# A change to a kernel

A Trainium2 kernel in Tile for eight cores. Each change is traced through the code before it is run; then its result is given, and at the end why.

## The inputs

From the reference program:

~~~python
kernel_name = 'mk_seq_postln_d1_jaxref_r8_d602ba'
_drawn_inputs = setup_float32
def setup_float32(seed: int=0):
    np.random.seed(seed)
    _w = jnp.asarray
    def _L0_attn_setup():
        import jax, jax.numpy as jnp
        import numpy as np
        DIM = 128
        N_HEADS = 16
        B, T = (2, 256)
        key = jax.random.key(0)
        ks = jax.random.split(key, 9)
        s = 1.0 / np.sqrt(DIM)
        return {'x': jax.random.normal(ks[0], (B, T, DIM), dtype=jnp.float32), 'Wq': jax.random.normal(ks[1], (DIM, DIM), dtype=jnp.float32) * s, 'bq': jnp.zeros((DIM,), dtype=jnp.float32), 'Wk': jax.random.normal(ks[2], (DIM, DIM), dtype=jnp.float32) * s, 'bk': jnp.zeros((DIM,), dtype=jnp.float32), 'Wv': jax.random.normal(ks[3], (DIM, DIM), dtype=jnp.float32) * s, 'bv': jnp.zeros((DIM,), dtype=jnp.float32), 'Wo': jax.random.normal(ks[4], (DIM, DIM), dtype=jnp.float32) * s, 'bo': jnp.zeros((DIM,), dtype=jnp.float32)}
    _L0_attn_in = _L0_attn_setup()
    def _L0_ffn_setup():
        import jax, jax.numpy as jnp
        import numpy as np
        B, S, D, E, F = (2, 128, 128, 14, 256)
        key = jax.random.key(0)
        k0, k1, k2, k3 = jax.random.split(key, 4)
        h = jax.random.normal(k0, (B, S, D), jnp.float32)
        gate_w = jax.random.normal(k1, (E, D), jnp.float32) * 0.02
        w1 = jax.random.normal(k2, (E, D, F), jnp.float32) * (1.0 / np.sqrt(D).astype(np.float32))
        b1 = jnp.zeros((E, F), jnp.float32)
        w2 = jax.random.normal(k3, (E, F, D), jnp.float32) * (1.0 / np.sqrt(F).astype(np.float32))
        b2 = jnp.zeros((E, D), jnp.float32)
        return {'h': h, 'gate_w': gate_w, 'w1': w1, 'b1': b1, 'w2': w2, 'b2': b2}
    _L0_ffn_in = _L0_ffn_setup()
    _d = {'L0_attn_x': _L0_attn_in['x'], 'L0_attn_Wq': _L0_attn_in['Wq'], 'L0_attn_bq': _L0_attn_in['bq'], 'L0_attn_Wk': _L0_attn_in['Wk'], 'L0_attn_bk': _L0_attn_in['bk'], 'L0_attn_Wv': _L0_attn_in['Wv'], 'L0_attn_bv': _L0_attn_in['bv'], 'L0_attn_Wo': _L0_attn_in['Wo'], 'L0_attn_bo': _L0_attn_in['bo'], 'L0_ffn_gate_w': _L0_ffn_in['gate_w'], 'L0_ffn_w1': _L0_ffn_in['w1'], 'L0_ffn_b1': _L0_ffn_in['b1'], 'L0_ffn_w2': _L0_ffn_in['w2'], 'L0_ffn_b2': _L0_ffn_in['b2']}
    _x0 = _d['L0_attn_x']
    _d['L0_attn_x'] = jax.random.normal(jax.random.fold_in(jax.random.key(0), 1), (8, 512, 128), dtype=_x0.dtype)
    del _x0
    return _d
def setup_float32(seed=0):
    import zlib
    import numpy as np
    out = dict(_drawn_inputs(seed))
    spreads = {'L0_attn_bq': (0.0, 0.63),
     'L0_attn_bk': (0.0, 0.8),
     'L0_attn_bv': (0.0, 0.1),
     'L0_attn_bo': (0.0, 0.1),
     'L0_ffn_b1': (0.0, 0.348),
     'L0_ffn_b2': (0.0, 0.1)}
    factors = {}
    for name, (base, spread) in spreads.items():
        noise = np.random.default_rng([zlib.crc32(name.encode()), seed]).standard_normal(out[name].shape)
        drawn = base * np.exp(spread * noise) if base else spread * noise
        out[name] = jnp.asarray(drawn.astype(out[name].dtype))
    for name, factor in factors.items():
        out[name] = (out[name] * factor).astype(out[name].dtype)
    return out
def setup_inputs():
    return {k: jnp.asarray(v).astype(jnp.bfloat16) for k, v in setup_float32(0).items()}
~~~

## The kernel

This version passes the check below.

~~~python
import math
import concourse.bass as bass
import concourse.tile as tile
import concourse.replica_groups as rg
from concourse import mybir
F32 = mybir.dt.float32
BF = mybir.dt.bfloat16
U32 = mybir.dt.uint32
I32 = mybir.dt.int32
ALU = mybir.AluOpType
ACTF = mybir.ActivationFunctionType
AX = mybir.AxisListType
PSUM = bass.MemoryType.PSUM
ENG = mybir.EngineType
D = 128
T = 512
H = 16
E = 14
F = 256
CQ = 20.0
CK = 8.5
SAFE = 1.0e31
SCALE = 1.0 / math.sqrt(float(D))
EPS = 1e-5
def input_shard_spec():
    return {"L0_attn_x": (("core_a", "core_b", "hbm"), None, None)}
def kernel(tc, ins, outs):
    nc = tc.nc
    out = outs[0]
    x_d = ins["L0_attn_x"]
    with (
        tc.tile_pool(name="const", bufs=1) as cp,
        tc.tile_pool(name="work", bufs=2) as wp,
        tc.tile_pool(name="pt", bufs=6) as ppool,
        tc.tile_pool(name="big", bufs=2, space=PSUM) as big,
        tc.tile_pool(name="small", bufs=2, space=PSUM) as small,
        tc.tile_pool(name="accp", bufs=2, space=PSUM) as accp,
        tc.tile_pool(name="dp", bufs=3, space=bass.MemoryType.DRAM) as dp,
        tc.tile_pool(name="hgp", bufs=7) as hgp,
    ):
        def c(shape, dt, name):
            return cp.tile(shape, dt, name=name)
        xq = c([128, 4, D], BF, "xq")
        wn = c([128, 4, D], BF, "wn")
        brow = c([128, 2, D], BF, "brow")
        xn = c([128, 4, D], BF, "xn")
        gn = c([128, D], BF, "gn")
        b2n = c([128, D], BF, "b2n")
        w1 = c([128, E, F], BF, "w1")
        w1l = c([128, E, F], BF, "w1l")
        w2 = c([128, E, 2, D], BF, "w2")
        bpad = c([128, 2, 2, 8, 16], BF, "bpad")
        wz = c([128, 512], BF, "wz")
        onesq = c([128, 128], BF, "onesq")
        warm = c([1, 2], F32, "warm")
        ident = c([128, 128], BF, "ident")
        wqp = c([128, 2, 2, 8, 16], BF, "wqp")
        hmask = c([128, 8, 128], BF, "hmask")
        va = c([128, 4, H, 9], BF, "va")
        mhalf = c([128, 1], F32, "mhalf")
        econ = c([128, 1], F32, "econ")
        epsc = c([128, 1], F32, "epsc")
        iota = c([128, E], F32, "iota")
        kT = c([128, 2, T], BF, "kT")
        qT = c([128, 2, T], BF, "qT")
        Qm = c([128, 4, H, 128], BF, "Qm")
        xT = c([128, 4, 128], BF, "xT")
        xTf = xT[:].rearrange("p b t -> p (b t)")
        wT = c([128, 2, 128], BF, "wT")
        gT = c([128, E], BF, "gT")
        bqk = c([128, 2], F32, "bqk")
        x1T = c([128, 2, 4, 128], BF, "x1T")
        x1 = c([128, 4, 128], F32, "x1")
        hl = c([128, 2, 4, 128], BF, "hl")
        wTt = c([128, 4, 128], BF, "wTt")
        web = c([128, 2, 128], BF, "web")
        wb = c([128, 3, E, 128], BF, "wb")
        wb3 = c([128, E, 128], BF, "wb3")
        good = c([1, 1], F32, "good")
        chk = c([128, 4, H], F32, "chk")
        ind = c([128, 2, 2, 1024], BF, "ind")
        goods = c([1, 8, 1], F32, "goods")
        least = c([1, 1], I32, "least")
        def load():
            nc.vector.memset(warm[:], 0.0)
            nc.vector.memset(bpad[:], 0.0)
            nc.vector.memset(bpad[0:1, 1, :, :, 8:10], 1.0)
            nc.vector.memset(bpad[0:1, 1, :, :, 10:14], 8.0)
            nc.vector.memset(bpad[0:1, 0, :, :, 10:14], -17.75)
            nc.gpsimd.memset(wz[:], 0.0)
            nc.gpsimd.memset(gn[:], 0.0)
            nc.gpsimd.memset(b2n[:], 0.0)
            nc.vector.memset(brow[:], 0.0)
            nc.scalar.activation(warm[:, 1:2], warm[:, 0:1], ACTF.Exp)
            sy = nc.sync
            sy.dma_start(out=xq[:], in_=x_d[0].rearrange("(p b) d -> p b d", b=4))
            sy.dma_start(out=wn[:, 1], in_=ins["L0_attn_Wk"][:, :])
            sy.dma_start(out=wn[:, 0], in_=ins["L0_attn_Wq"][:, :])
            for t, nm in enumerate(("L0_attn_bq", "L0_attn_bk")):
                sy.dma_start(out=bpad[0:1, t].rearrange("o g h i -> o (g h) i")[:, :, 0:8],
                             in_=ins[nm][:].rearrange("(o a i) -> o a i", o=1, i=8))
            sy.dma_start(out=wn[:, 2], in_=ins["L0_attn_Wv"][:, :])
            sy.dma_start(out=wn[:, 3], in_=ins["L0_attn_Wo"][:, :])
            sy.dma_start(out=brow[0:1, 0], in_=ins["L0_attn_bv"][:].unsqueeze(0))
            sy.dma_start(out=gn[0:E], in_=ins["L0_ffn_gate_w"][:, :])
            sy.dma_start(out=brow[0:1, 1], in_=ins["L0_attn_bo"][:].unsqueeze(0))
            for sp in range(2):
                sy.dma_start(out=xn[sp * 64:(sp + 1) * 64],
                             in_=x_d[0].rearrange("(b a s) d -> s a b d", b=4, s=2)[sp])
            sy.dma_start(
                out=w1l[:],
                in_=ins["L0_ffn_w1"][:, D - 1, :].unsqueeze(0).to_broadcast([128, E, F]),
            )
            sy.dma_start(out=w1[0:127], in_=ins["L0_ffn_w1"][:, 0:127, :].rearrange("e d f -> d e f"))
            sy.dma_start(out=w1[127:128], in_=ins["L0_ffn_b1"][:, :].unsqueeze(0))
            sy.dma_start(out=b2n[0:E], in_=ins["L0_ffn_b2"][:, :])
            sy.dma_start(out=w2[:], in_=ins["L0_ffn_w2"][:, :, :].rearrange("e (f h) d -> f e h d", h=2))
            nc.gpsimd.memset(ident[:], 0.0)
            nc.gpsimd.affine_select(
                out=ident[:], in_=ident[:], pattern=[[-1, 128]], compare_op=ALU.not_equal,
                fill=1.0, base=0, channel_multiplier=1)
            nc.vector.memset(wqp[:], 0.0)
            nc.vector.memset(onesq[:], 1.0)
            nc.vector.memset(hmask[:], 1.0)
            nc.gpsimd.affine_select(
                out=hmask[:], in_=hmask[:], pattern=[[-16, 8], [0, 128]], compare_op=ALU.is_ge,
                fill=0.0, base=0, channel_multiplier=1)
            nc.gpsimd.affine_select(
                out=hmask[:], in_=hmask[:], pattern=[[16, 8], [0, 128]], compare_op=ALU.is_ge,
                fill=0.0, base=15, channel_multiplier=-1)
            nc.vector.memset(va[:], 1.0)
            nc.vector.memset(epsc[:], EPS)
        tiles = [(0, 0, 0), (0, 0, 1), (1, 1, 0), (1, 0, 0), (1, 1, 1), (1, 0, 1)]
        for qb in (2, 3):
            for kb in ([0, 2, 1], [0, 3, 1, 2])[qb - 2]:
                for g in range(2):
                    tiles.append((qb, kb, g))
        sc, pt, av, nav = {}, {}, {}, {}
        def S(i):
            qb, kb, g = tiles[i]
            sc[i] = big.tile([128, 2, 512], F32, tag="b", name="sc")
            for hh in range(2):
                nc.tensor.matmul(
                    sc[i][:, hh], lhsT=kT[:, g, kb * 128:(kb + 1) * 128],
                    rhs=Qm[:, qb, g * 8 + hh * 4:g * 8 + hh * 4 + 4].rearrange("p h t -> p (h t)"),
                    start=True, stop=True)
        def X(i):
            qb, kb, g = tiles[i]
            pt[i] = ppool.tile([128, 8, 128], BF, tag="pt", name="pt")
            nc.scalar.activation(pt[i][:].rearrange("p h t -> p (h t)"),
                                 sc[i][:].rearrange("p a t -> p (a t)"), ACTF.Exp, scale=SCALE)
            if kb == qb:
                pv = pt[i][:].rearrange("p h (s a) -> p h s a", s=2)
                nc.gpsimd.affine_select(
                    out=pv, in_=pv, pattern=[[0, 8], [1, 2], [2, 64]], compare_op=ALU.is_ge,
                    fill=0.0, base=0, channel_multiplier=-1)
        def A(i):
            qb, kb, g = tiles[i]
            first = qb not in av
            nav[qb] = nav.get(qb, 0) + 1
            last = nav[qb] == 2 * qb + 2
            if first:
                av[qb] = accp.tile([128, H, 9], F32, tag="a", name=f"av{qb}")
            for h in range(8):
                nc.tensor.matmul(
                    av[qb][:, g * 8 + h], lhsT=pt[i][:, h], rhs=va[:, kb, g * 8 + h],
                    start=first and h == 0, stop=last and h == 7, skip_group_check=True)
        def ln_rs(r, tag):
            st = wp.tile([128, 6], F32, tag="st", name="st")
            mv = wp.tile([128, 2], F32, tag="mv", name="mv")
            nc.vector.bn_stats(st[:], r)
            nc.vector.bn_aggr(mv[:], st[:])
            rs = wp.tile([128, 1], F32, tag="rs", name="rs")
            nc.vector.tensor_scalar(rs[:], mv[:, 1:2], EPS, None, op0=ALU.add)
            nc.gpsimd.tensor_tensor(rs[:], rs[:], mhalf[:], op=ALU.pow)
            return mv, rs
        muls = []
        def fill():
            if muls:
                mul(muls.pop(0))
        def post(b, gap=(1, 1, 4, 1, 4), a=None):
            guard = a is None
            a = av[b] if guard else a
            rc = wp.tile([128, H], F32, tag="rc", name="rc")
            nc.vector.reciprocal(rc[:], a[:, :, 8])
            if guard and b < 3:
                nc.vector.tensor_tensor(chk[:, b], a[:, :, 8], rc[:], op=ALU.max)
            an = wp.tile([128, H, 8], BF, tag="an", name="an")
            nc.vector.tensor_tensor(an[:], a[:, :, 0:8], rc[:].unsqueeze(2).to_broadcast([128, H, 8]),
                                    op=ALU.mult)
            if guard and b == 3:
                nc.vector.tensor_tensor(chk[:, b], a[:, :, 8], rc[:], op=ALU.max)
            for _ in range(gap[0]):
                yield
            pat = small.tile([128, 128], BF, tag="s", name="pat")
            nc.tensor.transpose(pat[:], an[:].rearrange("p h i -> p (h i)"), ident[:])
            aT = wp.tile([128, 128], BF, tag="aT", name="aT")
            nc.vector.tensor_copy(aT[:], pat[:])
            for _ in range(gap[1]):
                yield
            po = small.tile([128, 128], F32, tag="s", name="po")
            nc.tensor.matmul(po[:], lhsT=onesq[:], rhs=brow[:, 1], start=True, stop=False)
            nc.tensor.matmul(po[:], lhsT=aT[:], rhs=wT[:, 1], start=False, stop=True)
            r = wp.tile([128, 128], F32, tag="r", name="r")
            nc.vector.tensor_tensor(r[:], po[:], xn[:, b], op=ALU.add)
            mv, rs = ln_rs(r[:], "a")
            if guard:
                fill()
            yield
            late = nc.gpsimd if guard and b == 3 else nc.vector
            late.tensor_scalar(x1[:, b], r[:], mv[:, 0:1], rs[:], op0=ALU.subtract, op1=ALU.mult)
            nc.vector.tensor_scalar(hl[:, 0, b, 0:127], r[:, 0:127], mv[:, 0:1], rs[:],
                                    op0=ALU.subtract, op1=ALU.mult)
            late.tensor_tensor(hl[:, 1, b], x1[:, b], hl[:, 0, b], op=ALU.subtract)
            for _ in range(gap[2] - 1):
                yield
            pxt = small.tile([128, 2, 128], BF, tag="s", name="pxt")
            for s in range(2):
                nc.tensor.transpose(pxt[:, s], hl[:, s, b], ident[:])
            nc.vector.tensor_copy(x1T[:, :, b], pxt[:])
            for _ in range(gap[3]):
                yield
            pl = small.tile([128, E], F32, tag="s", name="pl")
            for s in range(2):
                nc.tensor.matmul(pl[:], lhsT=x1T[:, s, b], rhs=gT[:], start=(s == 0), stop=(s == 1))
            lgt = wp.tile([128, E], F32, tag="lg", name="lg")
            lg = lgt[:]
            nc.vector.tensor_copy(lg, pl[:])
            m8 = wp.tile([128, 8], F32, tag="m8", name="m8")
            i8 = wp.tile([128, 8], U32, tag="i8", name="i8")
            nc.vector.max(m8[:], lg)
            u = wp.tile([128, 1], F32, tag="u", name="u")
            nc.vector.tensor_tensor(u[:], m8[:, 1:2], m8[:, 0:1], op=ALU.subtract)
            nc.gpsimd.tensor_tensor(u[:], econ[:], u[:], op=ALU.pow)
            nc.vector.max_index(i8[:], m8[:], lg)
            ix = wp.tile([128, 2], F32, tag="ix", name="ix")
            nc.vector.tensor_copy(ix[:], i8[:, 0:2])
            if guard:
                fill()
            yield
            dn = wp.tile([128, 1], F32, tag="dn", name="dn")
            nc.vector.tensor_scalar(dn[:], u[:], 1.0, 1e-10, op0=ALU.add, op1=ALU.max)
            nc.vector.reciprocal(dn[:], dn[:])
            slow = guard and b == 3
            if guard and b == 2:
                fill()
            if slow:
                yield
            wt = wp.tile([128, 2, E], F32, tag="wt", name="wt")
            nc.vector.tensor_scalar(wt[:, 0], iota[:], ix[:, 1:2], u[:], op0=ALU.is_equal, op1=ALU.mult)
            if slow:
                yield
            nc.vector.scalar_tensor_tensor(out=wt[:, 1], in0=iota[:], scalar=ix[:, 0:1], in1=wt[:, 0],
                                           op0=ALU.is_equal, op1=ALU.add)
            if slow:
                yield
            nc.vector.tensor_scalar(web[:, b % 2, 0:E], wt[:, 1], dn[:], None, op0=ALU.mult)
            for _ in range(gap[4] - 1):
                yield
            pwt = small.tile([128, 128], BF, tag="s", name="pwt")
            nc.tensor.transpose(pwt[:], web[:, b % 2], ident[:])
            nc.vector.tensor_copy(wTt[:, b], pwt[:])
            if b < 3:
                wd = dp.tile([E, 128], BF, tag="wd", name="wd")
                nc.sync.dma_start(out=wd[:], in_=wTt[0:E, b])
                nc.sync.dma_start(out=wb[:, b], in_=wd[:].unsqueeze(0).to_broadcast([128, E, 128]))
            yield
        def check():
            red = wp.tile([128, 1], F32, tag="red", name="red")
            okb = wp.tile([128, 1], BF, tag="okb", name="okb")
            for t in range(2):
                for j, (lim, op) in enumerate(((CQ, ALU.is_ge), (-CQ, ALU.is_le)) if t == 0 else
                                              ((CK, ALU.is_ge), (-CK, ALU.is_le))):
                    nc.vector.tensor_scalar(ind[:, t, j], (qT, kT)[t][:].rearrange("p g n -> p (g n)"), lim, None,
                                            op0=op)
                yield
            pnw = accp.tile([128, 512], F32, tag="a", name="pn")
            pn = pnw[:, 0:1]
            nc.tensor.matmul(pnw[:], lhsT=wz[:, 0:128], rhs=wz[:], start=True, stop=True)
            yield
            for j in range(32):
                nc.tensor.matmul(pn, lhsT=ind[:, j // 16, j // 8 % 2, j % 8 * 128:j % 8 * 128 + 128],
                                 rhs=onesq[:, 0:1], start=(j == 0), stop=(j == 31))
            yield
            nc.vector.tensor_reduce(red[:], chk[:].rearrange("p b h -> p (b h)"), axis=AX.X, op=ALU.max)
            yield
            nc.vector.tensor_scalar(red[:], red[:], SAFE, None, op0=ALU.is_le)
            yield
            nc.vector.scalar_tensor_tensor(out=okb[:], in0=pn, scalar=0.5, in1=red[:],
                                           op0=ALU.is_lt, op1=ALU.mult)
            yield
            pc = small.tile([1, 1], F32, tag="s", name="pc")
            nc.tensor.matmul(pc[:], lhsT=okb[:], rhs=onesq[:, 0:1], start=True, stop=True)
            nc.vector.tensor_copy(good[:], pc[:])
            yield
        def redo():
            ctr = wp.tile([128, 128], BF, tag="ctr", name="ctr")
            cv = ctr[:].rearrange("p (s a) -> p s a", s=2)
            nc.gpsimd.memset(ctr[:], 0.0)
            nc.gpsimd.affine_select(out=cv, in_=cv, pattern=[[1, 2], [2, 64]], compare_op=ALU.is_ge,
                                    fill=-1.0e30, base=0, channel_multiplier=-1)
            L = wp.tile([128, 1024], BF, tag="L", name="L")
            nc.vector.memset(L[:], 0.0)
            for t in range(2):
                for g in range(2):
                    pq = small.tile([128, 512], F32, tag="s", name="pq")
                    nc.tensor.matmul(pq[:], lhsT=wqp[:, t, g].rearrange("p h i -> p (h i)"), rhs=xTf[:, :],
                                     start=True, stop=False, skip_group_check=True)
                    for b in range(4):
                        nc.tensor.matmul(pq[:, b * 128:b * 128 + 128],
                                         lhsT=bpad[:, t, g].rearrange("p h i -> p (h i)"), rhs=onesq[:],
                                         start=False, stop=(b == 3), skip_group_check=True)
                    if t == 1:
                        nc.vector.tensor_copy(kT[:, g], pq[:])
                        continue
                    nc.vector.tensor_copy(qT[:, g].rearrange("p (b s a) -> p b s a", s=2, a=64),
                                          pq[:].rearrange("p (b a s) -> p b s a", s=2, a=64))
                    for b in range(4):
                        nc.vector.tensor_tensor(
                            Qm[:, b, g * 8:g * 8 + 8],
                            qT[:, g, b * 128:b * 128 + 128].unsqueeze(1).to_broadcast([128, 8, 128]),
                            hmask[:], op=ALU.mult)
            for qb in range(4):
                m = wp.tile([128, H], F32, tag="m", name="m")
                w = (qb + 1) * 128
                for h in range(H):
                    sp = small.tile([128, 512], F32, tag="s", name="sp")
                    nc.tensor.matmul(sp[:, 0:w], lhsT=Qm[:, qb, h], rhs=kT[:, h // 8, 0:w],
                                     start=True, stop=False, skip_group_check=True)
                    nc.tensor.matmul(sp[:, w - 128:w], lhsT=ctr[:], rhs=ident[:],
                                     start=False, stop=True, skip_group_check=True)
                    nc.vector.tensor_reduce(m[:, h:h + 1], sp[:, 0:w], axis=AX.X, op=ALU.max)
                nc.vector.tensor_scalar(m[:], m[:], -1.0, None, op0=ALU.mult)
                for g in range(2):
                    mg = m[:, g * 8:g * 8 + 8]
                    nc.vector.tensor_copy(L[:, 8:1024:144], mg)
                    nc.vector.tensor_tensor(L[:, 9:1024:144], mg, L[:, 8:1024:144], op=ALU.subtract)
                    for hh in range(2):
                        z = small.tile([128, 4, 128], F32, tag="s", name="z")
                        for i in range(4):
                            hl_ = hh * 4 + i
                            nc.tensor.matmul(z[:, i], lhsT=L[:, hl_ * 128:hl_ * 128 + 128], rhs=ident[:],
                                             start=(i == 0), stop=(i == 3), skip_group_check=True)
                        q = Qm[:, qb, g * 8 + hh * 4:g * 8 + hh * 4 + 4]
                        nc.vector.tensor_tensor(q, q, z[:], op=ALU.add)
                ra = accp.tile([128, H, 9], F32, tag="a", name="ra")
                for kb in range(qb + 1):
                    for g in range(2):
                        p_ = ppool.tile([128, 8, 128], BF, tag="pt", name="p_")
                        for hh in range(2):
                            s_ = small.tile([128, 512], F32, tag="s", name="s_")
                            nc.tensor.matmul(
                                s_[:], lhsT=kT[:, g, kb * 128:(kb + 1) * 128],
                                rhs=Qm[:, qb, g * 8 + hh * 4:g * 8 + hh * 4 + 4].rearrange("p h t -> p (h t)"),
                                start=True, stop=True)
                            nc.scalar.activation(p_[:, hh * 4:hh * 4 + 4].rearrange("p h t -> p (h t)"), s_[:],
                                                 ACTF.Exp, scale=SCALE)
                        if kb == qb:
                            pv = p_[:].rearrange("p h (s a) -> p h s a", s=2)
                            nc.gpsimd.affine_select(
                                out=pv, in_=pv, pattern=[[0, 8], [1, 2], [2, 64]], compare_op=ALU.is_ge,
                                fill=0.0, base=0, channel_multiplier=-1)
                        for h in range(8):
                            nc.tensor.matmul(
                                ra[:, g * 8 + h], lhsT=p_[:, h], rhs=va[:, kb, g * 8 + h],
                                start=(kb == 0 and g == 0 and h == 0), stop=(kb == qb and g == 1 and h == 7),
                                skip_group_check=True)
                yield qb, ra
        with tc.manual_schedule(engines={ENG.PE, ENG.Activation, ENG.SP, ENG.Pool}):
            load()
            psx = big.tile([128, 4, 128], BF, tag="b", name="psx")
            pwarm = accp.tile([128, 512], F32, tag="a", name="pwarm")
            def dummy(w):
                nc.tensor.matmul(pwarm[:, 0:w], lhsT=wz[:, 0:128], rhs=wz[:, 0:w], start=True, stop=True)
            for _ in range(3):
                dummy(384)
            for b in range(4):
                nc.tensor.transpose(psx[:, b], xq[:, b], ident[:])
            nc.vector.tensor_copy(xT[:, 0].rearrange("p (t b) -> p b t", b=4), psx[:, :, 0:32])
            psw = {}
            for i in (1, 0):
                psw[i] = small.tile([128, 128], BF, tag="s", name="psw")
                nc.tensor.transpose(psw[i][:], wn[:, i], ident[:])
            dummy(256)
            nc.scalar.copy(wqp[:, 1, :, :, 0:8], psw[1][:].rearrange("p (g h i) -> p g h i", g=2, h=8))
            nc.vector.tensor_copy(wqp[:, 0, :, :, 0:8], psw[0][:].rearrange("p (g h i) -> p g h i", g=2, h=8))
            nc.scalar.copy(xTf[:, 128:512].rearrange("p (t b) -> p b t", b=4), psx[:, :, 32:128])
            def wrow(t, g):
                return wqp[:, t, g].rearrange("p h i -> p (h i)")
            def brw(t, g):
                return bpad[:, t, g].rearrange("p h i -> p (h i)")
            ps0 = {}
            for t in (1, 0):
                ps0[t] = accp.tile([128, 2, 128], F32, tag="a", name="ps0")
                for g in range(2):
                    nc.tensor.matmul(ps0[t][:, g], lhsT=wrow(t, g), rhs=xT[:, 0], start=(g == 0), stop=False,
                                     skip_group_check=True)
            for t in (0, 1):
                for g in range(2):
                    nc.tensor.matmul(ps0[t][:, g], lhsT=brw(t, g), rhs=onesq[:], start=False, stop=True,
                                     skip_group_check=True)
            psb = small.tile([128, 2], F32, tag="s", name="psb")
            for k in range(2):
                nc.tensor.matmul(psb[:, k:k + 1], lhsT=brw(1, k),
                                 rhs=onesq[:, 0:1], start=(k == 0), stop=(k == 1), skip_group_check=True)
            nc.scalar.copy(kT[:, :, 0:128], ps0[1][:])
            def clipk(v):
                nc.vector.tensor_scalar(v, v, CK, -CK, op0=ALU.min, op1=ALU.max)
            nc.gpsimd.memset(mhalf[:], -0.5)
            nc.gpsimd.memset(econ[:], math.e)
            nc.gpsimd.memset(web[:], 0.0)
            nc.gpsimd.memset(hl[:, 0, :, 127:128], 1.0)
            nc.gpsimd.iota(iota[:], pattern=[[1, E]], base=0, channel_multiplier=0,
                           allow_small_or_imprecise_dtypes=True)
            nc.scalar.copy(bqk[:], psb[:])
            def mask(qb, g, h0, nh):
                nc.vector.tensor_tensor(
                    Qm[:, qb, g * 8 + h0:g * 8 + h0 + nh],
                    qT[:, g, qb * 128:qb * 128 + 128].unsqueeze(1).to_broadcast([128, nh, 128]),
                    hmask[:, h0:h0 + nh], op=ALU.mult)
            psk = {}
            def proj(t, g):
                psk[t, g] = small.tile([128, 384], F32, tag="s", name="ps")
                nc.tensor.matmul(psk[t, g][:], lhsT=wrow(t, g), rhs=xTf[:, 128:512], start=True, stop=(t == 1),
                                 skip_group_check=True)
                if t == 0:
                    nc.tensor.matmul(psk[t, g][:], lhsT=brw(t, g),
                                     rhs=onesq[:].unsqueeze(1).to_broadcast([128, 3, 128]),
                                     start=False, stop=True, skip_group_check=True)
            for g in range(2):
                nc.vector.tensor_scalar(qT[:, g, 0:128].rearrange("p (s a) -> p s a", s=2),
                                        ps0[0][:, g].rearrange("p (a s) -> p s a", s=2), CQ, -CQ,
                                        op0=ALU.min, op1=ALU.max)
                mask(0, g, 0, 4)
                if g == 0:
                    clipk(kT[:, :, 0:128])
                mask(0, g, 4, 4)
            for g in range(2):
                proj(1, g)
                nc.scalar.activation(kT[:, g, 128:512], psk[1, g][:], ACTF.Identity, bias=bqk[:, g:g + 1])
            S(0)
            proj(0, 0)
            S(1)
            proj(0, 1)
            psw2 = small.tile([128, 2, 128], BF, tag="s", name="psw2")
            for i in range(2):
                nc.tensor.transpose(psw2[:, i], wn[:, 2 + i], ident[:])
            for g in range(2):
                nc.vector.tensor_scalar(qT[:, g, 128:512].rearrange("p (b s a) -> p b s a", s=2, a=64),
                                        psk[0, g][:].rearrange("p (b a s) -> p b s a", s=2, a=64), CQ, -CQ,
                                        op0=ALU.min, op1=ALU.max)
                if g == 0:
                    clipk(kT[:, :, 128:256])
                mask(1, g, 0, 4)
                mask(1, g, 4, 4)
            clipk(kT[:, :, 256:512])
            X(0)
            X(1)
            S(2)
            nc.scalar.copy(wT[:], psw2[:])
            psv = accp.tile([128, 4, 128], F32, tag="a", name="psv")
            for b in range(4):
                nc.tensor.matmul(psv[:, b], lhsT=xT[:, b], rhs=wT[:, 0], start=(b == 0), stop=False,
                                 skip_group_check=True)
                nc.tensor.matmul(psv[:, b], lhsT=onesq[:], rhs=brow[:, 0], start=False, stop=(b == 3),
                                 skip_group_check=True)
            nc.vector.tensor_copy(va[:, :, :, 0:8], psv[:].rearrange("p b (h i) -> p b h i", h=H))
            posts = []
            n = len(tiles)
            avq = []
            clip = check()
            order = [1]
            def step():
                for p in list(posts)[::order[0]]:
                    with tc.high_priority():
                        done = next(p, "end") == "end"
                    if done:
                        posts.remove(p)
            sube = [0]
            subdep = []
            def w1sub():
                e = sube[0]
                if e < E:
                    sube[0] += 1
                    t = nc.vector.tensor_tensor(w1[0:127, e], w1[0:127, e], w1l[0:127, e], op=ALU.subtract)
                    tc.add_manual_dep(
                        t.ins, subdep[0].name,
                        mybir.DependencyInfo(mybir.DependencyClass.NoSync, mybir.DependencyReason.DATA),
                        reason="order")
            def runav(i):
                for d, j in sorted(avq):
                    if d > i:
                        break
                    avq.remove((d, j))
                    A(j)
                    qb = tiles[j][0]
                    if qb == 1 and not subdep:
                        subdep.append(gtc.ins)
                    if nav[qb] == 2 * qb + 2:
                        posts.append(post(qb, ((1, 1, 4, 1, 4), (1, 2, 4, 2, 4), (2, 1, 4, 1, 7), (1, 1, 6, 2, 3))[qb]))
            NP = E // 2
            chunks = [(qb, 1, e0, min(4, E - e0)) for qb in range(4) for e0 in range(0, E, 4)]
            N2 = len(chunks)
            hp, hg, y = {}, {}, {}
            def w1m(k):
                qb, nq, e0, ne = chunks[k]
                hp[k] = big.tile([128, 1024], F32, tag="b", name="hp")
                w = nq * 128
                for i in range(2 * ne):
                    e, fh = divmod(i, 2)
                    nc.tensor.matmul(hp[k][:, i * w:(i + 1) * w], lhsT=w1[:, e0 + e, fh:F:2],
                                     rhs=x1T[:, 0, qb:qb + nq].rearrange("p b t -> p (b t)"),
                                     start=(i * w % 512 == 0), stop=True, skip_group_check=True)
            def gelu(k):
                qb, nq, e0, ne = chunks[k]
                hg[k] = hgp.tile([128, 1024], BF, tag="hg", name="hg")
                w = 2 * ne * nq * 128
                nc.scalar.activation(hg[k][:, 0:w], hp[k][:, 0:w], ACTF.Gelu)
            def yinit(b):
                if True:
                    y[b] = accp.tile([128, 128], F32, tag="a", name="y")
                v = yv(b)
                nc.tensor.matmul(v, lhsT=wTt[:, b], rhs=b2n[:], start=True, stop=False, skip_group_check=True)
                for s in range(2):
                    nc.tensor.matmul(v, lhsT=ident[:], rhs=hl[:, s, b], start=False, stop=False,
                                     skip_group_check=True)
            def yv(b):
                return y[b][:]
            def bcast(k):
                qb, nq, e0, ne = chunks[k]
                wbp = small.tile([128, 4, 128], F32, tag="s", name="wbp")
                for e in range(ne):
                    nc.tensor.matmul(wbp[:, e], lhsT=ident[:, e0 + e:e0 + e + 1].to_broadcast([128, 128]),
                                     rhs=wTt[:, qb], start=(e == 0), stop=(e == ne - 1), skip_group_check=True)
                yield
                nc.scalar.copy(wb3[:, e0:e0 + ne], wbp[:, 0:ne])
                yield
            def mul(k):
                qb, nq, e0, ne = chunks[k]
                v = hg[k][:, 0:ne * 256].rearrange("p (e f t) -> p e f t", e=ne, f=2)
                nc.vector.tensor_tensor(
                    v, v, (wb3[:, e0:e0 + ne] if qb == 3 else wb[:, qb, e0:e0 + ne]).unsqueeze(2).to_broadcast(
                        [128, ne, 2, 128]), op=ALU.mult)
            def w2m(k):
                qb, nq, e0, ne = chunks[k]
                w = nq * 128
                for q in range(nq):
                    for i in range(2 * ne):
                        e, fh = divmod(i, 2)
                        nc.tensor.matmul(
                            yv(qb),
                            lhsT=hg[k][:, i * w + q * 128:i * w + (q + 1) * 128], rhs=w2[:, e0 + e, fh],
                            start=False,
                            stop=(fh == 1 and e0 + e == E - 1), skip_group_check=True)
            def fin(b, o, act):
                r = wp.tile([128, 128], F32, tag="r2", name="r2")
                nc.vector.tensor_scalar(r[:], yv(b), -100.0, 100.0, op0=ALU.max, op1=ALU.min)
                late = nc.vector if act else nc.gpsimd
                late.tensor_tensor(r[:], r[:], x1[:, b], op=ALU.add)
                yield
                st = wp.tile([128, 6], F32, tag="st", name="st")
                mv = wp.tile([128, 2], F32, tag="mv", name="mv")
                nc.vector.bn_stats(st[:], r[:])
                yield
                nc.vector.bn_aggr(mv[:], st[:])
                yield
                rs = wp.tile([128, 1], F32, tag="rs", name="rs")
                if not act:
                    nc.vector.tensor_scalar(rs[:], mv[:, 1:2], EPS, None, op0=ALU.add)
                    nc.gpsimd.tensor_tensor(rs[:], rs[:], mhalf[:], op=ALU.pow)
                else:
                    nc.scalar.activation(rs[:], mv[:, 1:2], ACTF.Sqrt, bias=epsc[:])
                    nc.vector.reciprocal(rs[:], rs[:])
                yield
                late.tensor_scalar(o, r[:], mv[:, 0:1], rs[:], op0=ALU.subtract, op1=ALU.mult)
            for i in range(n):
                if i == n - 1:
                    w1m(0)
                step()
                if i >= 2:
                    X(i)
                if 2 < i + 2 < n:
                    S(i + 2)
                if i == 0:
                    psg = small.tile([128, 128], BF, tag="s", name="psg")
                    nc.tensor.transpose(psg[:], gn[:], ident[:])
                    gtc = nc.vector.tensor_copy(gT[:], psg[:, 0:E])
                if i < 4:
                    mask(2 + i // 2, i % 2, 0, 8)
                if i in (5, 6):
                    next(clip)
                avq.append((i + (3 if tiles[i][0] == tiles[i][1] else 1), i))
                runav(i)
                if i >= 6:
                    w1sub()
        with tc.manual_schedule(engines={ENG.DVE, ENG.PE, ENG.Activation, ENG.SP, ENG.Pool}):
            ob = [c([128, 128], BF, f"ob{b}") for b in range(4)]
            runav(99)
            step()
            w1m(1)
            next(clip)
            bc = []
            nxt = 0
            gelu(0)
            fins = []
            order[0] = -1
            for k in range(N2 + 1):
                if k + 1 < N2:
                    gelu(k + 1)
                    if bc:
                        next(bc.pop())
                if k == N2:
                    nc.scalar.activation(warm[:, 1:2], warm[:, 0:1], ACTF.Sqrt)
                if k == 0:
                    step()
                while nxt <= min(N2 - 1, 1 if k == 0 else k if k < 10 else k - 1):
                    muls.append(nxt)
                    nxt += 1
                if k < 13:
                    for f in fins:
                        next(f, None)
                while k > 9 and muls:
                    fill()
                if k >= 13:
                    for f in fins:
                        next(f, None)
                def down():
                    for j in range(N2):
                        if min(j + 2, max(j + 1, 14)) == k:
                            if j % 4 == 0:
                                yinit(j // 4)
                            w2m(j)
                if k == 13:
                    down()
                if k + 2 < N2:
                    w1m(k + 2)
                step()
                if 7 <= k < 11:
                    bc.append(bcast(k + 5))
                    next(bc[-1])
                while muls and muls[0] < k:
                    fill()
                if k != 13:
                    down()
                step()
                if k in (0, 2, 3, 4, 6):
                    next(clip)
                if k in (6, 10, 13):
                    fins.append(fin(k // 4 - 1, ob[k // 4 - 1][:], False))
                for f in fins:
                    next(f, None)
            for f in fins:
                for _ in f:
                    pass
            for _ in fin(3, ob[3][:], True):
                pass
        every = [c([64, 7, 2, 128], BF, f"every{h}") for h in range(4)]
        def send(cc, h, o):
            for arm in tc.SwitchCoreId([ENG.Pool, ENG.SP], n=128):
                base = arm.logical - arm.logical % 8
                rank = arm.logical % 8
                phys = [rg.logical_to_physical_core_id(base + k, 0) for k in range(8)]
                masks = [rg.get_dma_mask_from_physical(phys[k], phys[0]) for k in range(8)]
                if rank != 0:
                    peer = rg.CoreAddress.from_physical(phys[0])
                    for sp in range(2):
                        cc.remote_dma(every[h][:, rank - 1, sp], o[sp * 64:(sp + 1) * 64],
                                      remote_sem=cc.sems[h], pid=peer.pnc, routing_id=peer.rid,
                                      dma_engine_mask=masks[rank])
                else:
                    if h == 0:
                        cc.wait_entry_barrier(synchronizes=[every[0][:]])
                    for sp in range(2):
                        nc.sync.dma_start(
                            out=out[0, h * 128:h * 128 + 128, :].rearrange("(a s) d -> s a d", s=2)[sp],
                            in_=o[sp * 64:(sp + 1) * 64])
                    cc.wait_inc(cc.sems[h], 2 * sum(bin(m).count("1") for m in masks[1:]),
                                acquire=[every[h][:]])
                    nc.sync.dma_start(
                        out=out[1:8, h * 128:h * 128 + 128, :].rearrange("r (a s) d -> a r (s d)", s=2),
                        in_=every[h][:].rearrange("a r s d -> a r (s d)"))
        group = [list(range(8))]
        with tc.collective(replica_groups=group, shared_outs=[e[:] for e in every] + [goods[:]], sems=5) as cc:
            inc = cc.remote_dma_broadcast_einops(goods[:], good[:], remote_sem=cc.sems[4], repeat="R p f -> S p R f")
            for h, o in enumerate(ob):
                send(cc, h, o)
            cc.wait_inc(cc.sems[4], inc, acquire=[goods[:]])
        nc.vector.tensor_reduce(least[:], goods[:].rearrange("o r f -> o (r f)"), axis=AX.X, op=ALU.min)
        ok = nc.values_load(least[0:1, 0:1])
        with tc.If(ok < 128, preferred_fallthrough_block=False):
            for qb, ra in redo():
                for _ in post(qb, a=ra[:]):
                    pass
            for k in range(N2):
                w1m(k)
                gelu(k)
                if k >= 12:
                    for _ in bcast(k):
                        pass
                mul(k)
                if k % 4 == 0:
                    yinit(k // 4)
                w2m(k)
                if k % 4 == 3:
                    for _ in fin(k // 4, ob[k // 4][:], False):
                        pass
            with tc.collective(replica_groups=group, shared_outs=[e[:] for e in every], sems=4) as cc:
                for h, o in enumerate(ob):
                    send(cc, h, o)
~~~

## The check

Each version is built for the chip and then run in the instruction-level simulator with its race detector on. The run must end, and the outputs must be finite and agree with the reference within bounds. A version can fail by a data race, a semaphore race, a deadlock, NaN or inf, wrong values, a read of memory that it has not written, or a refusal by the build. The simulator fills memory that was never written with NaN and refuses most reads of bytes that still belong to an earlier tile. Tile gives a tile its slot at its first write; tiles of one tag take their slots in the order in which the code first writes them, while other ready work may be reordered; a deadlock over slots is found when the kernel is built.

## Change 1, to the kernel above

~~~diff
--- before.py
+++ after.py
@@ -497,7 +497,7 @@
                     if qb == 1 and not subdep:
                         subdep.append(gtc.ins)
                     if nav[qb] == 2 * qb + 2:
-                        posts.append(post(qb, ((1, 1, 4, 1, 4), (1, 2, 4, 2, 4), (2, 1, 4, 1, 7), (1, 1, 6, 2, 3))[qb]))
+                        posts.append(post(qb, ((1, 1, 4, 1, 4), (1, 2, 4, 2, 3), (2, 1, 4, 1, 8), (1, 1, 8, 2, 2))[qb]))
             NP = E // 2
             chunks = [(qb, 1, e0, min(4, E - e0)) for qb in range(4) for e0 in range(0, E, 4)]
             N2 = len(chunks)
@@ -613,7 +613,7 @@
                     nc.scalar.activation(warm[:, 1:2], warm[:, 0:1], ACTF.Sqrt)
                 if k == 0:
                     step()
-                while nxt <= min(N2 - 1, 1 if k == 0 else k if k < 10 else k - 1):
+                while nxt <= min(N2 - 1, k + 1 if k < 3 else k if k < 10 else k - 1):
                     muls.append(nxt)
                     nxt += 1
                 if k < 13:
@@ -621,6 +621,8 @@
                         next(f, None)
                 while k > 9 and muls:
                     fill()
+                if k == 14:
+                    fins.append(fin(2, ob[2][:], False))
                 if k >= 13:
                     for f in fins:
                         next(f, None)
@@ -635,17 +637,17 @@
                 if k + 2 < N2:
                     w1m(k + 2)
                 step()
-                if 7 <= k < 11:
-                    bc.append(bcast(k + 5))
+                if 8 <= k < 12:
+                    bc.append(bcast(k + 4))
                     next(bc[-1])
-                while muls and muls[0] < k:
+                while muls and muls[0] < (4 if k < 3 else k):
                     fill()
                 if k != 13:
                     down()
                 step()
                 if k in (0, 2, 3, 4, 6):
                     next(clip)
-                if k in (6, 10, 13):
+                if k in (6, 10):
                     fins.append(fin(k // 4 - 1, ob[k // 4 - 1][:], False))
                 for f in fins:
                     next(f, None)
~~~

### Trace

1. Hunks.
 - Hunk 1 alters the yield counts of `post`: qb 1 `gap[4]` 4→3; qb 2 `gap[4]` 7→8; qb 3 `gap[2]` 6→8 and `gap[4]` 3→2. It moves writes of `web`, `wTt`, `wb`, `x1T` and "small" tiles.
 - Hunk 2 lets chunks enter `muls` earlier for k<3 (`hg`, `wb`).
 - Hunk 3 appends `fin(2, ...)` at k=14, ahead of the fins loop (accp `y[2]`, tags r2/st/mv/rs).
 - Hunk 4 moves `bcast` to k=8..11 with `k + 4` (small `wbp`, `wb3`), and the fill limit becomes 4 for k<3.
 - Hunk 5 drops 13 from the fin list.

2. Start points. `tiles` has 20 entries. Diagonal tiles reach A at i+3, others at i+1. qb 0 completes at i=4, qb 1 at i=7 (tile 4, d=7), qb 2 at i=12 (tiles 9 and 11), qb 3 in `runav(99)`. A post gets its first `next` in the following step. Name the step after `runav(99)` s0. The k=0 trip has three steps, s1, s2, s3; later trips have s(2k+2) mid and s(2k+3) at the end. `order[0] = -1` puts post 3 ahead of post 2 from s1.

3. Hunk 1, qb 1. Yields are 1+2+1+3+2+1+2+1 = 13, so `pwt`, `wTt[:, 1]` and the `wb[:, 1]` DMA fall in the 13th next. i=8..19 gives twelve, so the 13th is s0; before it was s1. `web[:, 1]` was written in the 11th (i=18), so the transpose reads written data. The twelve nexts inside the first schedule block issue the same instructions as before.

4. qb 2. Seven nexts fall in i=13..19, so next n is s(n-8). Yields before the last segment are 2+1+1+3+1+1+7 = 16, so `wb[:, 2]` is issued in the 17th, s9, the end of k=3. Can `web[:, 0]` be overwritten meanwhile? It is written at s2 and the only other post of the main path that uses it, post 0, transposed it at i=16. Post 3 uses index 1, written at s16, after post 1 read it at s0.

5. qb 3. Next n is s(n-1). `hl` is written at the 4th (s3). Seven yields follow, so `pxt` is the 11th (s10, k=4 mid). `w1m(12)`, the first reader of `x1T[:, 0, 3]`, is issued at k=10. Two yields later `pl` is the 13th (s12). `dn` is the 14th, `wt` the 15th and 16th, `web` the 17th (s16). One yield on, `pwt` and `wTt[:, 3]` are the 18th, s17, the end of k=7.

6. Does the old `bcast` place matter now? At k=7 it stood after s16, which would precede the write at s17. The new `if 8 <= k < 12` starts it at k=8 after s18, so `rhs=wTt[:, qb]` is written first. The arguments are k+4 = 12, 13, 14, 15, the same chunks. The second next, the `nc.scalar.copy(wb3...)`, comes at k=9, 10, 11, 12, where `k + 1 < N2` holds. The first reader, `mul(12)`, enters at k=13 (limit k-1=12), and 13, 14, 15 enter at k=14, 15, 16. All follow their copies.

7. Slots of tag "s" (2). `wbp` is held from k=8 to the start of k=9. Post 3 ends at its 19th next, s18, before the first `wbp`. Each `bc.pop()` copy precedes the next `wbp`. `pc` is opened at k=6 and copied at once. Every other tile of the tag in this block is read in the segment that writes it, so two slots suffice and PE, taken in order, never waits on a later copy.

8. Hunk 2: is `hg[j]` present when `mul(j)` is called? At trip k `gelu(k + 1)` has been issued first. Limits are 1, 2, 3 for k=0, 1, 2, then 3 at k=3 and 4 at k=4. The largest index never exceeds k+1. `wb[:, 0]` was issued by post 0: 12 yields starting at i=5, so the 12th at i=16, before any mul.

9. Fills in order. At s1 `muls` is empty. At s2 it holds [0, 1]; post 3's third next fills 0, then post 2's `b == 2` fill takes 1. k=1 appends 2 and the limit of 4 fills it. k=2 appends 3 and fills it. k=4 appends 4, left waiting because 4<4 is false. At s12 (k=5) post 3's fill takes 4, whose `wb[:, 1]` came at s0. k=6 fills 5, k=9 fills 8, whose `wb[:, 2]` came at s9. At k=10 and later everything is drained. No chunk is filled twice, as `pop(0)` removes it.

10. Does every `w2m(j)` follow `mul(j)`? `down` gives k=j+2 for j≤12; j=13 shares k=14; j=14 has 15; j=15 has 16. For k=2, `mul(0)` came at s2. For middle trips, j=k-2<k was filled before `down()`. At k=13 the early `down()` takes j=11, appended and filled at k=12. At k=14, j=12 came at k=13 and j=13 at k=14 through `while k > 9 and muls`. At 15 and 16 the chunk is appended and drained in the same trip before the later `down()`.

11. Hunk 3 and accp (2 slots). Order is av2, av3, pn, y0, y1, y2, y3. The check generator yields once per t, so its eight yields match its eight calls: `pn` opens after s0 and its last read is at k=4. y0 opens at k=2 in the slot of av3, read at s0. y1 opens at k=6 in pn's slot. `fin(0)` reads y0 at the end of k=6, so y2 at k=10 has a slot. `fin(1)` reads y1 at the end of k=10, so y3 at k=14 has a slot. `fin(2)` now reads y2 at k=14 before `down()`; the last write, `w2m(11)`, was at k=13, and y3 does not need y2's slot.

12. Does `fin(2)` finish? Its nexts are k=14 mid and end, k=15 mid and end, k=16 mid: five segments, ending with the write of `ob[2]`. The drain loop would take any remainder. `fin(3)` begins afterwards, so tags r2, st, mv and rs hold at most two tiles. With 13 removed, 6 and 10 give `k // 4 - 1` = 0 and 1, so each fin is appended once.

13. hp and hg. `w1m(k + 2)` still follows `gelu(k + 1)`, so two big slots suffice. hg live chunks stay about j=k-2 to k+1, below seven. Neither placement was altered.

14. Wp tags and the redo arm. Post 3's `lg`, `m8`, `u`, `ix`, `dn`, `wt` open at s12 to s14, long after post 2's at s1 and s2. The redo arm calls `post(qb, a=ra[:])` with the default gap and its own mul order, so it is unaffected. No new operand, shape or engine appears; the `mul`, `bcast` and `fin` bodies are unchanged.

15. Weighing. No read moved ahead of its writer, and no slot is wanted before its holder's last access in program order. The narrowest point is `bcast(12)` reading `wTt[:, 3]`, written only one step earlier at s17; `if 8 <= k < 12` closes it. Next is `mul(3)` at k=2, closed by `gelu(k + 1)` in the same trip. The forecast is that the version passes.

Verdict before the run: it passes the check (chance of passing: 94 in 100).

### Result

The version passed the check.

## Why change 1 passed

A near version read memory that it had not written, or went out of bounds:

~~~text
concourse.bass_interp.WorkerFailure: Worker process crashed during simulation: 1 (exit code 1), 2 (exit code 1), 3 (exit code 1), 4 (exit code 1), 5 (exit code 1), 6 (exit code 1), 7 (exit code 1), 8 (exit code 1)
Worker 1 raised RuntimeError: Attempt to read data for sbuf tensor wTt_148 (id: 37) accessed memory that's uninitialized
(The other workers' errors are in this exception's `raised`, and on stderr.)
~~~

From that version to this one:

~~~diff
--- before.py
+++ after.py
@@ -638,6 +638,6 @@
                     w1m(k + 2)
                 step()
-                if 7 <= k < 11:
-                    bc.append(bcast(k + 5))
+                if 8 <= k < 12:
+                    bc.append(bcast(k + 4))
                     next(bc[-1])
                 while muls and muls[0] < (4 if k < 3 else k):
~~~

The change delays post 3. With gap `(1, 1, 8, 2, 2)`, seventeen yields come before `pwt`, so `nc.vector.tensor_copy(wTt[:, b], pwt[:])` for b=3 runs in the 18th `next`. The first is the `step()` after `runav(99)`, the next three belong to k=0, and each later trip takes two. The 18th is therefore the closing step of k=7.

The first reader of that slice is `bcast(12)`, whose first `next` issues matmuls with `rhs=wTt[:, qb]`. `if 8 <= k < 12` with `bcast(k + 4)` starts it after the middle step of k=8, so the write stands earlier in the code.

The near version keeps `if 7 <= k < 11` and `bcast(k + 5)`. It reaches the same chunk 12 between the two steps of k=7, one step before the write. Its message names that tensor: "sbuf tensor wTt_148", "uninitialized". The message does not name the reading instruction; it is the `bcast(12)` matmul, since these lines are all that differ and no other read of a `wTt` slice there stands before its write.

The far end holds too: the copies into `wb3` come at k=9 to 12, and `mul(12)` enters at k=13. The deciding rule is the check's: a read of never-written memory by a plain matmul, as here, fails, and Tile cannot order a read behind a write issued later in the code.

On a chip. No chip run of this version is shown, and a pass in the simulator leaves that open.

The trace in hindsight. The forecast was right. Steps 5 and 6 decided it: the count placing `wTt[:, 3]` in the closing step of k=7, and the test of the old `bcast` place against it. The near version's failure agrees with that count. Recounted, the yields of posts 0 to 3, the order of fills, the trip of each `w2m`, the accp order and the five segments of `fin(2)` agree with the code. Two details are false, and neither touches the forecast. Step 5 calls `w1m(12)` the first reader of `x1T[:, 0, 3]`, but the `pl` matmul of post 3 reads it at s12, two steps after the write at s10 and well before k=10. Step 1 names a fifth hunk, but the printed diff has four, and the fourth also drops 13. The pass settles the doubts over `wTt`, `wb3`, `hg` and the slots of the "small" and accp pools in the main path. No step rested on a guess or on left-out lines.

To carry over. When yield counts of a generator are changed, recount the trip in which each result is written and compare it with the fixed trip index at which another generator first reads it, including its place before or after the `step()` calls of that trip.
